# A change to a kernel

A Trainium2 kernel in Tile for eight cores. Each change is traced through the code before it is run; then its result is given, and at the end why.

## The inputs

From the reference program:

~~~python
kernel_name = 'mk_macaron_d2_jaxref_r8_7416b0'
~~~

The reference program's inputs, by name, type and shape, before any split over the cores:

~~~text
L0_attn_x: bfloat16 [4, 1024, 128]
L0_attn_Wq: bfloat16 [128, 128]
L0_attn_bq: bfloat16 [128]
L0_attn_Wk: bfloat16 [128, 128]
L0_attn_bk: bfloat16 [128]
L0_attn_Wv: bfloat16 [128, 128]
L0_attn_bv: bfloat16 [128]
L0_attn_Wo: bfloat16 [128, 128]
L0_attn_bo: bfloat16 [128]
L0_attn_projection: bfloat16 [16, 32, 8]
L0_ffn_expert_sel: bfloat16 [32, 128]
L0_ffn_keys: bfloat16 [32, 128, 64]
L0_ffn_values: bfloat16 [32, 64, 128]
L1_attn_P_q: bfloat16 [16, 128, 64]
L1_attn_P_k: bfloat16 [16, 128, 64]
L1_attn_P_v: bfloat16 [16, 128, 64]
L1_attn_P_o: bfloat16 [16, 128, 64]
L1_ffn_Wg: bfloat16 [128, 8]
L1_ffn_W1: bfloat16 [8, 128, 512]
L1_ffn_b1: bfloat16 [8, 512]
L1_ffn_W2: bfloat16 [8, 512, 128]
L1_ffn_b2: bfloat16 [8, 128]
~~~

## The kernel

This version passes the check below. Parts that the changes do not touch are left out, as marked.

~~~python
import numpy as np
import concourse.bass as bass
import concourse.tile as tile
from concourse import mybir
from concourse.libnrt import PhysicalAddress, get_dma_mask_from_physical, logical_to_physical_core_id
F32 = mybir.dt.float32
F16 = mybir.dt.float16
BF = mybir.dt.bfloat16
ALU = mybir.AluOpType
AF = mybir.ActivationFunctionType
AX = mybir.AxisListType
GROUPS = [list(range(8))]
PAIRS = [[0, 1], [2, 3], [4, 5], [6, 7]]
STOP = 99
def input_shard_spec():
    return {"L0_attn_x": (("core_a", "core_b"), None, None)}
def _tables():
    p = np.arange(128)
    f16 = np.zeros((128, 580), np.float16)
    f16[:, 0:128] = np.eye(128)
    f16[:, 128:256] = p[:, None] < p[None, :]
    f16[:, 256:384] = p[:, None] <= p[None, :]
# ... lines 23 to 47 left out
def kernel(tc, ins, outs):
    nc = tc.nc
    V, S, P, T = nc.vector, nc.scalar, nc.gpsimd, nc.tensor
# ... lines 51 to 61 left out
    with st:
        cp = st.enter_context(tc.sbuf_pool(name="const", bufs=1))
        wk = st.enter_context(tc.sbuf_pool(name="work", bufs=2))
        hp = st.enter_context(tc.sbuf_pool(name="hid", bufs=6))
        def ct(shape, dt, name):
            return cp.tile(shape, dt, name=name)
# ... lines 68 to 77 left out
        ident = c16[:, 0:128]
        LT = c16[:, 128:256]
        bm = c16[:, 384:388]
        hsel = c16[:, 388:452]
        AT = c16[:, 452:580]
# ... lines 83 to 109 left out
        b2 = ct([8, 128], BF, "b2")
# ... lines 111 to 125 left out
        w1r = wk.tile([128, 8, 512], BF, name="d16", bufs=2)
# ... lines 127 to 146 left out
        P.affine_select(out=cmask[:, 0:128], in_=cmask[:, 0:128], pattern=[[-1, 128]], compare_op=ALU.is_ge, fill=-1.0e30, base=0, channel_multiplier=1)
# ... lines 148 to 151 left out
        def prep_w1(e0, e1):
            for e in range(e0, e1):
                for h in range(2):
                    P.tensor_tensor(w1p[:, e, h * 256 : h * 256 + 256], w1[:, e, h * 256 : h * 256 + 256], w1r[:, e, h * 256 : h * 256 + 256], ALU.subtract)
            if e0 == 0:
                P.tensor_copy(b1f[:], b1[:])
            n = 16 * (e1 - e0)
            nc.sync.dma_start(out=w1p[0:1, e0:e1, :].rearrange("o e f -> o (e f)"), in_=b1f[16 * e0 : 16 * e1, :])
        x = ct([128, 4, 128], F32, "xres")
        xin2 = xin[:].rearrange("p (j a) d -> p j a d", a=2)
        mm = T.matmul
        E = mybir.EngineType
        def warm(bank, n):
            for _ in range(n):
                mm(bank, lhsT=tenth[:], rhs=tenth[:].unsqueeze(1).to_broadcast([128, 4, 128]), start=True, stop=True, skip_group_check=True)
        class LN:
            def __init__(self, update=None):
                self.st = wk.tile([128, 4, 6], F32, name="bnst")
                self.mv = wk.tile([128, 4, 2], F32, name="bnmv")
                self.ve = wk.tile([128, 4], F32, name="ve")
                self.rs = wk.tile([128, 4], F32, name="rs")
                if update is None:
                    return
                for h in (0, 2):
                    update(h)
# ... lines 177 to 185 left out
                self.rstd(2)
            def half(self, h, update):
                for j in (h, h + 1):
                    update(j)
                    self.stats(j)
                for j in (h, h + 1):
                    self.aggr(j)
                self.rstd(h)
            def stats(self, j):
                V.bn_stats(self.st[:, j, :], x[:, j, :])
            def aggr(self, j):
                V.bn_aggr(self.mv[:, j, :], self.st[:, j, :])
            def rstd(self, q):
                V.tensor_scalar(self.ve[:, q : q + 2], self.mv[:, q : q + 2, 1], 1e-5, None, ALU.add)
                P.tensor_tensor(self.rs[:, q : q + 2], self.ve[:, q : q + 2], mhalf[:, 0:2], ALU.pow)
        junk = ct([128, 1], F32, "junk")
        def table(func, ln=None):
            S.activation(junk[:], mhalf[:, 0:1] if ln is None else ln.mv[:, 3, 1:2], func, scale=0.0)
        class Transposed:
            def __init__(self, ps, fill, one=False, tag="sm"):
                self.ps, self.fill, self.tag = ps, fill, tag
                self.xn = wk.tile([128, 4, 128], F16, name="xn")
                if one:
                    P.memset(self.xn[:, :, 0:1], 1.0)
                self.xnT = wk.tile([128, 512], F16, name="xnT")
            def half(self, hh):
                pt = self.ps.tile([128, 2, 128], F16, name=self.tag, bufs=2 if self.tag == "sm" else 1)
                for j in (2 * hh, 2 * hh + 1):
                    self.fill(self.xn[:, j, :], j)
                    T.transpose(pt[:, j - 2 * hh, :], self.xn[:, j, :], ident)
                (V.tensor_copy if hh else S.copy)(self.xnT[:, hh * 256 : hh * 256 + 256], pt[:].rearrange("p a b -> p (a b)"))
        def transposed(ps, fill, one=False, tag="sm"):
            t = Transposed(ps, fill, one, tag)
            t.half(0)
            t.half(1)
            return t.xnT
        def normalized(ln, one):
            f = 1 if one else 0
            return lambda o, j: V.tensor_scalar(o[:, f:], x[:, j, f:], ln.mv[:, j, 0:1], ln.rs[:, j : j + 1], ALU.subtract, ALU.mult)
        def layernorm_T(ps, ln, one=False, tag="sm"):
            return transposed(ps, normalized(ln, one), one, tag)
        outv = out[:, :, :].rearrange("b (j a p) d -> b a p j d", a=2, p=128)
        ob = ct([128, 4, 128], BF, "ob")
        fin = {}
        def finish(h):
            if not fin:
                every = wk.tile([128, 8, 512], BF, name="d16", bufs=2)
# ... lines 233 to 247 left out
            with tc.If(pid == 0):
                for r in range(8):
                    src = every[:, r] if r else ob[:, h : h + 2]
                    eng = (nc.sync, nc.scalar)[r % 2] if h else nc.sync
                    eng.dma_start(out=outv[r // 2, r % 2][:, h : h + 2], in_=src)
        eselT = ct([128, 32], F16, "eselT")
        kcol = keys[:].rearrange("d e f -> d (e f)").rearrange("d (p t) -> d t p", t=16)
        def prep_ffn(ps):
            pe = ps.tile([128, 32], BF, name="sm", bufs=2)
            T.transpose(pe[:], esel[:], identb[0:32, 0:32])
            V.tensor_copy(eselT[:], pe[:])
        def ffn0(ps, ln, mid, late):
            xcT = transposed(ps, lambda o, j: V.tensor_scalar(o, x[:, j, :], ln.mv[:, j, 0:1], None, ALU.subtract))
            rs = ln.rs
            rsb = rs[:].unsqueeze(2).to_broadcast([128, 4, 32])
            lg = ps.tile([128, 4, 32], F32, name="sm", bufs=2)
            for j in range(4):
                mm(lg[:, j, :], lhsT=xcT[:, j * 128 : (j + 1) * 128], rhs=eselT[:], start=True, stop=True, skip_group_check=True)
            hs = {}
            def up(t):
                ph = ps.tile([128, 512], F32, name="ph", bufs=4)
                mm(ph[:], lhsT=kcol[:, t, :], rhs=xcT[:], start=True, stop=True)
                r = hp.tile([128, 512], F16, name="r", bufs=16)
                S.activation(r[:], ph[:], AF.Relu)
                hs[t] = r
            up(0)
            up(1)
            lgs = wk.tile([128, 4, 32], F32, name="lgs")
            V.tensor_tensor(lgs[:], lg[:], rsb, ALU.mult)
            th = wk.tile([128, 4, 32], F32, name="th")
            S.activation(th[:], lgs[:], AF.Tanh, scale=0.5)
            mx = wk.tile([128, 4, 8], F32, name="mx")
            msk = wk.tile([128, 4, 32], F32, name="msk")
            gt = wk.tile([128, 4, 128], F16, name="gt")
            gp = ps.tile([128, 4, 128], F16, name="sm", bufs=2)
# ... lines 283 to 301 left out
            g16 = wk.tile([128, 512], F16, name="g16")
            V.tensor_copy(g16[:], gp[:].rearrange("p a b -> p (a b)"))
            y = ps.tile([128, 4, 128], F32, name="y", bufs=1)
            pool_t = (3, 8)
            hh_ = {}
            def gate(t):
                hh_[t] = hp.tile([128, 512], F16, name="h", bufs=8)
                (P if t in pool_t else V).tensor_tensor(hh_[t][:], hs[t][:], g16[:], ALU.mult)
            order = [0, 1, 2, 4, 5, 6, 3, 7, 9, 10, 8, 11, 12, 13, 14, 15]
            def down(k):
                t = order[k]
                for j in range(4):
                    mm(y[:, j, :], lhsT=hh_[t][:, j * 128 : (j + 1) * 128], rhs=vals[:, t, :], start=(k == 0 and j == 0), stop=(k == 15), skip_group_check=True)
# ... lines 315 to 329 left out
            warm(ps.tile([128, 512], F32, name="ph", bufs=4)[:], 8)
# ... lines 331 to 337 left out
        def prep_attn0_pool():
            P.memset(pexp[:], 0.0)
            for g in range(4):
                P.tensor_tensor(
                    pexp[:, g, g * 32 : (g + 1) * 32].rearrange("p (h d) -> p h d", h=4),
                    proj[:, g, :].unsqueeze(1).to_broadcast([128, 4, 8]),
                    bm.unsqueeze(2).to_broadcast([128, 4, 8]),
                    ALU.mult,
                )
        def prep_attn0(ps):
            pp = ps.tile([128, 4, 128], F16, name="ph", bufs=4)
            for g in range(4):
                T.transpose(pp[:, g, :], pexp[:, g, :], ident)
            pw = ps.tile([128, 2, 128], F32, name="pr", bufs=1)
            for i in range(2):
                mm(pw[:, i, :], lhsT=wqkv[:, i * 128 : (i + 1) * 128], rhs=AT, start=True, stop=True, skip_group_check=True)
            S.copy(wT[:, :, 1:128], pw[:, :, 1:128])
            S.copy(Pblk[:], pp[:].rearrange("p a b -> p (a b)"))
        def prep_attn0_late(ps):
            pz = ps.tile([128, 384], F32, name="pr", bufs=1)
            mm(pz[:], lhsT=AT, rhs=wqkv[:], start=True, stop=False)
            mm(pz[:], lhsT=ident[0:1, :], rhs=brow[0:1, 0:3, :], start=False, stop=True)
            for i, W in enumerate((WkP, WqP)):
                pm = ps.tile([128, 512], F32, name="ph", bufs=4)
                mm(pm[:], lhsT=wT[:, 1 - i, :], rhs=Pblk[:], start=True, stop=True)
                S.copy(W[:], pm[:])
            S.copy(wqkvp[:], pz[:])
        def attn0(ps, ln):
            xnT = layernorm_T(ps, ln, True)
            qk32 = wk.tile([128, 4, 256], F32, name="qsq", bufs=1)
            v1 = wk.tile([128, 4, 16, 9], BF, name="v1")
            P.memset(v1[:, :, :, 8:9], 1.0)
            ss = wk.tile([128, 4, 32], F32, name="ss")
            nrm = wk.tile([128, 4, 32], F32, name="nrm")
            rk = wk.tile([128, 4, 16], F32, name="rk")
            vk = wk.tile([128, 4, 16, 9], BF, name="vk")
            nq = wk.tile([128, 4, 16], F16, name="nq")
            kvp = ps.tile([128, 4, 36], F32, name="y", bufs=1)
            kf = []
            def sums(q):
                V.tensor_reduce(ss[:, q, 16:32], qk32[:, q, 128:256].rearrange("p j (h d) -> p j h d", d=8), AX.X, ALU.add)
                S.activation(nrm[:, q, 16:32], ss[:, q, 16:32], AF.Sqrt)
            def recip(q):
                V.tensor_scalar(nrm[:, q, 16:32], nrm[:, q, 16:32], 1e-8, None, ALU.add)
                V.reciprocal(rk[:, q], nrm[:, q, 16:32])
            def scale_v(i):
                V.tensor_tensor(vk[:, i], v1[:, i], rk[:, i, :].unsqueeze(2).to_broadcast([128, 16, 9]), ALU.mult)
            def kv(i):
                for g in range(4):
                    mm(kvp[:, g, :], lhsT=kf[i][:, g * 128 : (g + 1) * 128], rhs=vk[:, i, 4 * g : 4 * g + 4, :], start=(i == 0 and g == 0), stop=False, skip_group_check=True)
                mm(kvp[:].rearrange("p g c -> p (g c)"), lhsT=tenth[:], rhs=v1[:, i], start=False, stop=(i == 3), skip_group_check=True)
            def proj_qkv(j):
                xj = xnT[:, j * 128 : (j + 1) * 128]
                tag = "pr" if j == 2 else "sm"
                pq_ = ps.tile([128, 384], F32, name=tag, bufs=1 if j == 2 else 2)
                mm(pq_[:], lhsT=xj, rhs=wqkvp[:], start=True, stop=True)
                S.activation(qk32[:, j, :], pq_[:, 0:256], AF.Square)
                V.tensor_copy(v1[:, j, :, 0:8], pq_[:, 256:384].rearrange("p (h d) -> p h d", h=16))
            def proj_k(j):
                pk_ = ps.tile([128, 512], F32, name="ph", bufs=4)
                mm(pk_[:], lhsT=xnT[:, j * 128 : (j + 1) * 128], rhs=WkP[:], start=True, stop=True)
                kt = wk.tile([128, 512], F16, name="kf", bufs=4)
                kf.append((kt, pk_))
            def relu_k(j):
                kt, pk_ = kf[j]
                S.activation(kt[:], pk_[:], AF.Relu)
                kf[j] = kt
# ... lines 405 to 424 left out
            kvx = wk.tile([128, 4, 9], F32, name="kvx")
            for h in range(4):
                V.tensor_copy(kvx[32 * h : 32 * h + 32], kvp[32 * h : 32 * h + 32, :, 9 * h : 9 * h + 9])
            kva = wk.tile([128, 8, 36], F32, name="kva")
# ... lines 429 to 435 left out
            for g in range(4):
                pf = ps.tile([128, 512], F32, name="ph", bufs=4)
                mm(pf[:], lhsT=WqP[:, g * 128 : (g + 1) * 128], rhs=xnT[:], start=True, stop=True)
                q_ = wk.tile([128, 512], F16, name="kf", bufs=4)
# ... lines 440 to 443 left out
            pnT = ps.tile([16, 4, 128], F16, name="sm", bufs=2)
            for j in range(4):
                T.transpose(pnT[:, j, :], nq[:, j, :], ident)
            nqT = wk.tile([16, 512], F16, name="nqT")
            V.tensor_copy(nqT[:], pnT[:].rearrange("p a b -> p (a b)"))
            xb = wk.tile([128, 4, 128], F32, name="xb", bufs=1)
            P.tensor_tensor(xb[:], x[:], brow[:, 3, :].unsqueeze(1).to_broadcast([128, 4, 128]), ALU.add)
            prep_w1(4, 8)
            pg = ps.tile([128, 8], F32, name="pr", bufs=1)
# ... lines 453 to 461 left out
            kvs = wk.tile([128, 4, 9], F32, name="kvs")
            base = (pid // 2) * 2
            V.tensor_tensor(
                kvs[:].rearrange("p g c -> p (g c)"),
                kva[:, bass.ds(base, 1), :].rearrange("p a c -> p (a c)"),
                kva[:, bass.ds(base + 1, 1), :].rearrange("p a c -> p (a c)"),
                ALU.add,
            )
            kvb = wk.tile([128, 4, 4, 9], BF, name="kvb")
# ... lines 471 to 473 left out
            kss = ps.tile([16, 144], F32, name="sm", bufs=2)
            for g in range(4):
                mm(kss[:, 36 * g : 36 * g + 36], lhsT=hsel[:, g * 16 : g * 16 + 16], rhs=kvb[:, g].rearrange("p h c -> p (h c)"), start=True, stop=True, skip_group_check=True)
            ks = wk.tile([16, 144], F16, name="ks")
            V.tensor_copy(ks[:], kss[:])
            o4s = []
            for hh in range(2):
                op = ps.tile([128, 2, 144], F32, name="ph", bufs=4)
                for i in range(2):
                    js = slice((2 * hh + i) * 128, (2 * hh + i + 1) * 128)
                    for g in range(4):
                        mm(op[:, i, 36 * g : 36 * g + 36], lhsT=qp[g][:, js], rhs=kvb[:, g].rearrange("p h c -> p (h c)"), start=(g == 0 and i == 0), stop=False, skip_group_check=True)
                o4s.append(op)
            for hh in range(2):
                for i in range(2):
                    js = slice((2 * hh + i) * 128, (2 * hh + i + 1) * 128)
                    mm(o4s[hh][:, i, :], lhsT=nqT[:, js], rhs=ks[:], start=False, stop=True, skip_group_check=True)
            o4s = [o_[:].rearrange("p j (h c) -> p j h c", c=9) for o_ in o4s]
            den = wk.tile([128, 4, 16], F32, name="den")
            o16 = wk.tile([128, 4, 128], F16, name="o16")
            y = ps.tile([128, 4, 128], F32, name="y", bufs=1)
            pts = []
            for hh in range(2):
                q = slice(2 * hh, 2 * hh + 2)
                V.scalar_tensor_tensor(den[:, q], nrm[:, q, 0:16], 1e-6, o4s[hh][:, :, :, 8], ALU.mult, ALU.max)
            for hh in range(2):
                q = slice(2 * hh, 2 * hh + 2)
                V.reciprocal(den[:, q], den[:, q])
            for hh in range(2):
                pt = ps.tile([128, 2, 128], F16, name="sm", bufs=2)
                for j in (2 * hh, 2 * hh + 1):
                    V.tensor_tensor(o16[:, j].rearrange("p (h d) -> p h d", d=8), o4s[hh][:, j - 2 * hh, :, 0:8], den[:, j, :].unsqueeze(2).to_broadcast([128, 16, 8]), ALU.mult)
                    T.transpose(pt[:, j - 2 * hh, :], o16[:, j, :], ident)
                oT = wk.tile([128, 2, 128], F16, name="oT")
                S.copy(oT[:], pt[:])
                pts.append(oT)
            table(AF.Exp)
            for hh in range(2):
                for j in (2 * hh, 2 * hh + 1):
                    mm(y[:, j, :], lhsT=pts[hh][:, j - 2 * hh, :], rhs=wo[:], start=True, stop=True, skip_group_check=True)
            for s_ in range(2):
                for half in range(2):
                    prep_P(ps, "q", "k", M16, 8.0, s_, half, S, "ph", 4)
            warm(ps.tile([128, 512], F32, name="ph", bufs=4)[:], 6)
            return LN(lambda j: V.tensor_tensor(x[:, j, :], y[:, j, :], xb[:, j, :], ALU.add))
        def moe_up(hs, g, ps, xnT, tag, h=None, bufs=2):
            q, e = divmod(g, 8)
            ph = ps.tile([128, 1024], F32, name=tag, bufs=bufs)[:].rearrange("p (c t) -> p c t", c=4)
            for c in range(4):
                mm(ph[:, c, :], lhsT=w1p[:, e, c * 128 : (c + 1) * 128], rhs=xnT[:, q * 256 : q * 256 + 256], start=True, stop=True, skip_group_check=True)
            if h is None:
                h = hp.tile([128, 4, 256], F16, name="gh", bufs=8)[:]
            S.activation(h, ph, AF.Gelu)
            hs[g] = h
        def moe(ps, xnT, hs, end=None):
            last = end is None
            lgp = ps.tile([128, 4, 8], F32, name="sm", bufs=2)
            for j in range(4):
                mm(lgp[:, j, :], lhsT=xnT[:, j * 128 : (j + 1) * 128], rhs=wgp[:], start=True, stop=True, skip_group_check=True)
            lg = wk.tile([128, 4, 8], F32, name="mlg")
            V.tensor_copy(lg[:], lgp[:])
            m1v = wk.tile([128, 4, 1], F32, name="m1v")
            V.tensor_reduce(m1v[:, :, 0], lg[:], AX.X, ALU.max)
            m12 = wk.tile([128, 4, 16], F16, name="m12")
            b8 = [128, 4, 8]
            V.tensor_tensor(m12[:, :, 0:8], lg[:], m1v[:].to_broadcast(b8), ALU.is_equal)
            l2 = wk.tile([128, 4, 8], F32, name="l2")
            V.scalar_tensor_tensor(l2[:], m12[:, :, 0:8], -1.0e30, lg[:], ALU.mult, ALU.add)
            m2v = wk.tile([128, 4, 1], F32, name="m2v")
            V.tensor_reduce(m2v[:, :, 0], l2[:], AX.X, ALU.max)
            V.tensor_tensor(m12[:, :, 8:16], l2[:], m2v[:].to_broadcast(b8), ALU.is_equal)
            cps = ps.tile([16, 4], F32, name="sm", bufs=2)
            for j in range(4):
                mm(cps[:, j : j + 1], lhsT=m12[:, j, :], rhs=ones_c[:], start=True, stop=True, skip_group_check=True)
            cnt = wk.tile([16, 4], F32, name="cnt")
            V.tensor_copy(cnt[:], cps[:])
            call = wk.tile([16, 8, 4], F32, name="call")
            with tc.collective(replica_groups=GROUPS, shared_outs=[call[:]], sems=1) as cc:
                (recv,) = cc.sems
                cc.remote_dma_broadcast_einops(call[:], cnt[:], remote_sem=recv, repeat="R p f -> S p R f")
                cc.wait_inc(recv, 16, acquire=[call[:]])
            ex = wk.tile([128, 4, 9], F32, name="ex")
            V.tensor_tensor(ex[:, :, 0:8], lg[:], m1v[:].to_broadcast(b8), ALU.subtract)
            V.tensor_tensor(ex[:, :, 8:9], m2v[:], m1v[:], ALU.subtract)
            ee = wk.tile([128, 4, 9], F32, name="ee")
            tt = wk.tile([128, 4, 9], F32, name="tt")
            S.activation(tt[:], ex[:], AF.Tanh, scale=0.5)
            rt = wk.tile([128, 4, 9], F32, name="rt")
            V.tensor_scalar(rt[:], tt[:], -1.0, 1.0, ALU.mult, ALU.add)
            V.reciprocal(rt[:], rt[:])
            V.scalar_tensor_tensor(ee[:], tt[:], 1.0, rt[:], ALU.add, ALU.mult)
            se = wk.tile([128, 4, 1], F32, name="se")
            V.tensor_reduce(se[:, :, 0], ee[:, :, 0:8], AX.X, ALU.add)
            de = wk.tile([128, 4, 1], F32, name="de")
            V.scalar_tensor_tensor(de[:], se[:], 1e-9, ee[:, :, 8:9], ALU.mult, ALU.add)
            V.tensor_scalar(de[:], de[:], 1.0, 2.0, ALU.add, ALU.mult)
            g12 = wk.tile([128, 4, 2], F32, name="g12")
            V.reciprocal(g12[:, :, 0:1], de[:])
            V.tensor_tensor(g12[:, :, 1:2], g12[:, :, 0:1], ee[:, :, 8:9], ALU.mult)
            wm = wk.tile([128, 4, 2, 8], F32, name="wm")
            V.tensor_tensor(wm[:], m12[:].rearrange("p j (a e) -> p j a e", a=2), g12[:].unsqueeze(3).to_broadcast([128, 4, 2, 8]), ALU.mult)
            def weights():
                tmp = wk.tile([16, 4, 32], F32, name="ctmp")
                cf = call[:].rearrange("p r j -> p (r j)")
                V.tensor_tensor(tmp[:], per[:, 0:128].rearrange("p (j c) -> p j c", j=4), cf.unsqueeze(1).to_broadcast([16, 4, 32]), ALU.mult)
                off = wk.tile([16, 4], F32, name="coff")
                V.tensor_reduce(off[:], tmp[:], AX.X, ALU.add)
                tot = wk.tile([16, 1], F32, name="ctot")
                V.tensor_reduce(tot[:], cf, AX.X, ALU.add)
                r16 = wk.tile([16, 4, 16], F32, name="r16")
                t16 = wk.tile([16, 16], F32, name="t16")
                V.tensor_scalar(t16[:], per[:, 144:160], tot[:, 0:1], None, ALU.mult)
                for j in range(4):
                    V.scalar_tensor_tensor(r16[:, j, :], per[:, 128:144], off[:, j : j + 1], t16[:], ALU.mult, ALU.add)
                pos = ps.tile([128, 4, 16], F32, name="sm", bufs=2)
                mm(pos[:].rearrange("p a b -> p (a b)"), lhsT=LT, rhs=m12[:].rearrange("p a b -> p (a b)"), start=True, stop=False, skip_group_check=True)
                mm(pos[:].rearrange("p a b -> p (a b)"), lhsT=ones16[:], rhs=r16[:].rearrange("p a b -> p (a b)"), start=False, stop=True, skip_group_check=True)
                kw = wk.tile([128, 4, 16], F32, name="kw")
                V.scalar_tensor_tensor(kw[:], pos[:], 2048.0, wm[:].rearrange("p j a e -> p j (a e)"), ALU.is_lt, ALU.mult)
                wt = wk.tile([128, 4, 8], F32, name="wt")
                V.tensor_tensor(wt[:], kw[:, :, 0:8], kw[:, :, 8:16], ALU.add)
                return wt
            ln = LN()
            nxt = None if last else Transposed(ps, normalized(ln, False))
            def down(g, wt):
                q, e = divmod(g, 8)
                ye = ps.tile([128, 2, 128], F32, name="ye", bufs=2)
                for c in range(4):
                    for i in range(2):
                        mm(ye[:, i, :], lhsT=hs[g][:, c, i * 128 : (i + 1) * 128], rhs=w2[:, e, c, :], start=(c == 0 and i == 0), stop=(c == 3), skip_group_check=True)
                def upd(j, o=None):
                    V.scalar_tensor_tensor(x[:, j, :] if o is None else o, ye[:, j - 2 * q, :], wt[:, j, e : e + 1], x[:, j, :], ALU.mult, ALU.add)
                if e < 7:
                    upd(2 * q)
                    upd(2 * q + 1)
                elif last:
                    for j in (2 * q, 2 * q + 1):
                        upd(j, ob[:, j, :])
                else:
                    ln.half(2 * q, upd)
            more = {}
            def up(g):
                if last and g % 4 == 0:
                    more[0] = wk.tile([128, 4, 1024], F16, name="et", bufs=2)[:].rearrange("p k (c t) -> p k c t", c=4)
                moe_up(hs, g, ps, xnT, "ph", more[0][:, g % 4] if last else None)
            if last:
                for g in range(8, 12):
                    up(g)
            else:
                for g in range(3):
                    up(g)
            wt = weights()
            w16 = wk.tile([128, 4, 8], F16, name="w16")
            V.tensor_copy(w16[:], wt[:])
            pwT = ps.tile([8, 4, 128], F16, name="sm", bufs=2)
            for j in range(4):
                T.transpose(pwT[:, j, :], w16[:, j, :], ident)
            wT8 = wk.tile([8, 4, 128], F16, name="wT8")
            V.tensor_copy(wT8[:], pwT[:])
            pb2 = ps.tile([128, 4, 128], F32, name="sm", bufs=2)
            for j in range(4):
                mm(pb2[:, j, :], lhsT=wT8[:, j, :], rhs=b2[:], start=True, stop=True, skip_group_check=True)
            V.tensor_tensor(x[:], pb2[:], x[:], ALU.add)
            if last:
                for g in range(16):
                    if g < 4:
                        up(12 + g)
                    down(g, wt)
                return
            for g in range(3, 16):
                up(g)
                down(g - 3, wt)
                if g == 12:
                    nxt.half(0)
            return end(lambda g: down(g, wt), nxt, ln)
        M16 = ct([128, 16, 128], F16, "M16")
        W16 = ct([128, 16, 128], F16, "W16")
        dsc = nc.dram_tensor("dsc", [16, 512], F16)
        tr = {}
        def prep_T(ps, nm_, src, half, eng, tag, bufs):
            if half == 0:
                tr[nm_] = ct([128, 8, 128], BF, nm_ + "T")
            tp = ps.tile([128, 4, 128], BF, name=tag, bufs=bufs)
            for i in range(4):
                p_ = half * 4 + i
                T.transpose(tp[:, i, :], src[:, 2 * p_ : 2 * p_ + 2, :].rearrange("p a b -> p (a b)"), identb[:])
            eng(tr[nm_][:, half * 4 : half * 4 + 4, :], tp[:])
        def prep_P(ps, l_, r_, res, c_, s_, half, eng, tag, bufs):
            Mv = res[:].rearrange("d (p s) c -> d p s c", s=2)
            pm = ps.tile([128, 4, 128], F32, name=tag, bufs=bufs)
            for i in range(4):
                p_ = half * 4 + i
                mm(pm[:, i, :], lhsT=tr[l_][64 * s_ : 64 * s_ + 64, p_, :], rhs=tr[r_][64 * s_ : 64 * s_ + 64, p_, :], start=True, stop=True, skip_group_check=True)
            o = Mv[:, half * 4 : half * 4 + 4, s_, :]
            if eng is S:
                S.mul(o, pm[:], c_)
            else:
                V.tensor_scalar(o, pm[:], c_, None, ALU.mult)
        at = {}
        def exchange(q):
            c = slice(256 * q, 256 * q + 256)
            xnT, xo = at["xnT"], at["xo"]
            with tc.collective(replica_groups=GROUPS, shared_outs=[xo[:, c]], sems=1, stream="pair%d" % q) as cc:
                (recv,) = cc.sems
                for arm in tc.SwitchCoreId([mybir.EngineType.Pool], n=128):
                    me = arm.pa
                    peer = PhysicalAddress.from_phys(logical_to_physical_core_id(arm.logical ^ 1, arm.logical // 128))
                    cc.remote_dma(xo[:, c], xnT[:, c], remote_sem=recv, pid=peer.pnc, routing_id=peer.rid, dma_engine_mask=get_dma_mask_from_physical(me.phys, peer.phys))
                cc.wait_inc(recv, 16, acquire=[xo[:, c]])
        zs = {}
        adds = []
        ets = {}
        def zhead(ps, q, h, tag, bufs):
            xnT = at["xnT"]
            pz = ps.tile([128, 512], F32, name=tag, bufs=bufs)[:, 0:256]
            mm(pz, lhsT=M16[:, h, :], rhs=xnT[:, 256 * q : 256 * q + 256], start=True, stop=True)
            zt = wk.tile([128, 256], F16, name="zt", bufs=5)
            on_v = h % 2 == 0 or h == 15 if q else h % 3 < 2
            (V.tensor_copy if on_v else S.copy)(zt[:], pz)
            zs[q, h] = zt
        def rowtile(lg, o, h, j, et):
            w = 128 * (j + 1)
            big = j >= 2
            xnT, xo = at["xnT"], at["xo"]
            zj = zs[j // 2, h][:, (j % 2) * 128 : (j % 2) * 128 + 128]
            mm(lg[:, o - w : o], lhsT=zj, rhs=xnT[:, 0:w], start=True, stop=False, skip_group_check=True)
            mm(lg[:, o : o + w], lhsT=zj, rhs=xo[:, 0:w], start=big, stop=False, skip_group_check=True)
            if j == 0:
                mm(lg[:, o - 128 : o + 128], lhsT=identb[:], rhs=cmask[:], start=False, stop=True, skip_group_check=True)
            else:
                mm(lg[:, o - 128 : o], lhsT=identb[:], rhs=cmask[:, 0:128], start=False, stop=True, skip_group_check=True)
                mm(lg[:, o + w - 128 : o + w], lhsT=identb[:], rhs=cmask[:, 128:256], start=False, stop=True, skip_group_check=True)
            nm = wk.tile([128, 1], F32, name="nm", bufs=8)
            V.tensor_reduce(nm[:], lg[:, o - w : o + w], AX.X, ALU.max, negate=True)
            c = 512 if big else 256
            S.activation(et[:, c - w : c + w], lg[:, o - w : o + w], AF.Exp, bias=nm[:, 0:1], accum_out=at["SS"][:, h, j : j + 1])
        def diag(q, h, e2, split=False):
            dg = wk.tile([128, 2, 128], BF, name="dg", bufs=6)
            if split:
                for i in (1, 0):
                    P.tensor_tensor(dg[:, i], e2[:, i], identb[:], ALU.mult)
            else:
                P.tensor_tensor(dg[:], e2, identb[:].unsqueeze(1).to_broadcast([128, 2, 128]), ALU.mult)
            def add():
                dps = at["dps"]
                for i in (1, 0):
                    j = 2 * q + i
                    mm(dps[:, h, j : j + 1], lhsT=dg[:, i, :], rhs=ones_c[:], start=(q == 0 and h == 0 and i == 1), stop=True, skip_group_check=True)
            adds.append(add)
        def headA(ps, h, tag, ztag, zbufs):
            if h % 4 == 0:
                ets[0] = wk.tile([128, 4, 1024], BF, name="et", bufs=2)[:].rearrange("p k (s c) -> p (k s) c", s=2)
# ... lines 726 to 729 left out
            rowtile(ps.tile([128, 512], F32, name="t1", bufs=3) if tag == "t1" else ps.tile([128, 1024], F32, name=tag, bufs=2), 256, h, 1, et[:, s0 + 1])
            if "dps" in at and h >= 4:
                adds.pop(0)()
            rowtile(ps.tile([128, 512], F32, name="sm", bufs=2), 256, h, 0, et[:, s0])
# ... lines 734 to 736 left out
        def attn1_start(ps, down, nxt, ln):
            at["xnT"] = nxt.xnT
            at["xo"] = wk.tile([128, 512], F16, name="xo")
            at["SS"] = wk.tile([128, 16, 4], F32, name="SS")
            exchange(0)
            with tc.manual_schedule(engines={E.PE, E.Activation, E.DVE, E.Pool}):
# ... lines 743 to 745 left out
                down(14)
                zhead(ps, 0, 1, "sm", 2)
                down(15)
                headA(ps, 0, "ph", "sm", 2)
                nxt.half(1)
                for h in range(1, 4):
                    headA(ps, h, "ph", "sm", 2)
        def attn1(psX):
            exchange(1)
            xnT = at["xnT"]
            SS = at["SS"]
            dbank = psX.tile([128, 512], F32, name="dps", bufs=1)
            at["dps"] = dps = dbank[:, 0:64].rearrange("p (h j) -> p h j", j=4)
            y = [dbank[:, 64:320].rearrange("p (j d) -> p j d", j=2)]
            dd = wk.tile([128, 16, 4], F16, name="dd")
            sx = [hp.tile([128, 512], F16, name="r", bufs=16) for h in range(16)]
            d16 = [wk.tile([128, 16, 256], F16, name="d16", bufs=2) for q in range(2)]
            def ratio(q, h0, h1):
                rS = wk.tile([128, 16, 2], F32, name="rS")
                js = slice(2 * q, 2 * q + 2)
                V.reciprocal(rS[:, h0:h1], SS[:, h0:h1, js])
                V.tensor_tensor(dd[:, h0:h1, js], dps[:, h0:h1, js], rS[:, h0:h1], ALU.mult)
            def turn(q, h0, h1):
                pdT = ps.tile([16, 2, 128], F16, name="lgB", bufs=1)
                for i in range(2):
                    T.transpose(pdT[0 : h1 - h0, i, :], dd[:, h0:h1, 2 * q + i], ident)
                return pdT
            def turned(h0, h1, pdT):
                ddT = wk.tile([16, 256], F16, name="ddT")
                V.tensor_copy(ddT[0 : h1 - h0, :], pdT[0 : h1 - h0].rearrange("p a b -> p (a b)"))
                return ddT
            def spread(q, h0, h1, ddT):
                o = dsc[h0:h1, 256 * q : 256 * q + 256]
                nc.sync.dma_start(out=o, in_=ddT[0 : h1 - h0, :])
                for a_ in range(h0, h1, 8):
                    b_ = min(a_ + 8, h1)
                    nc.sync.dma_start(out=d16[q][:, a_:b_, :], in_=dsc[a_:b_, 256 * q : 256 * q + 256][None].partition_broadcast(128)[:, 0])
            def scale(q, h, eng):
                c = slice(256 * q, 256 * q + 256)
                eng.tensor_tensor(sx[h][:, c], d16[q][:, h, :], xnT[:, c], ALU.mult)
            ydone = [0, 0]
            def out_proj(q, upto):
                if len(y) <= q:
                    y.append(ps.tile([128, 2, 128], F32, name="lgB", bufs=1))
                for h in range(ydone[q], upto):
                    for i in range(2):
                        j = 2 * q + i
                        mm(y[q][:, i, :], lhsT=sx[h][:, j * 128 : (j + 1) * 128], rhs=W16[:, h, :], start=(q == 1 and h == 0 and i == 0), stop=(h == 15), skip_group_check=True)
                ydone[q] = upto
            ln = LN()
            upd = lambda j: V.tensor_tensor(x[:, j, :], y[j // 2][:, j % 2, :], x[:, j, :], ALU.add)
            cut = {8: (0, 7), 12: (7, 11)}
            def headB(h):
                if h % 2 == 0:
                    ets[1] = wk.tile([128, 4, 1024], BF, name="et", bufs=2)
                et = ets[1]
                s0 = 2 * (h % 2)
                lg = ps.tile([128, 1024], F32, name="lgA", bufs=3)
                rowtile(lg, 512, h, 3, et[:, s0 + 1])
                for _ in range(max(len(adds) - 1, 0) if h else 2):
                    adds.pop(0)()
                if h == 2:
                    ratio(0, 0, 16)
                if h in cut:
                    ratio(1, *cut[h])
                if h < 14:
                    zhead(ps, 1, h + 2, "lgB", 1)
                if h == 13:
                    upd(0)
                    upd(1)
                if h == 14:
                    ln.aggr(0)
                    ln.aggr(1)
                    ln.rstd(0)
                lg = ps.tile([128, 1024], F32, name="lgA", bufs=3)
                rowtile(lg, 512, h, 2, et[:, s0])
                if h == 2:
                    spread(0, 0, 16, turned(0, 16, turn(0, 0, 16)))
                if h in cut:
                    spread(1, *cut[h], turned(*cut[h], turn(1, *cut[h])))
                if h == 13:
                    ln.stats(0)
                    ln.stats(1)
                if 5 <= h < 13:
                    scale(0, 2 * (h - 5), P)
                    scale(0, 2 * (h - 5) + 1, P)
                if 13 <= h < 15:
                    for k_ in range(3):
                        scale(1, 3 * (h - 13) + k_, P)
                diag(1, h, et[:, s0 : s0 + 2, 384:512], h == 15)
                if 8 <= h < 13:
                    out_proj(0, (2, 6, 9, 12, 16)[h - 8])
                if h >= 13:
                    warm(ps.tile([128, 512], F32, name="lgB", bufs=1)[:], 2)
            hs = {}
            up = lambda g: moe_up(hs, g, ps, nxt.xnT, "lgA", None, 3)
            everything = {E.PE, E.Activation, E.DVE, E.Pool}
            with tc.psum_pool(name="psE", bufs=1, reuse_waits="tile") as ps:
                with tc.manual_schedule(engines=everything):
                    for h in range(4, 16):
                        headA(ps, h, "t1", "z", 2)
            with tc.psum_pool(name="psF", bufs=1, reuse_waits="tile") as ps, tc.manual_schedule(engines=everything):
                nxt = Transposed(ps, normalized(ln, True), True, "lgB")
                for h in range(16):
                    headB(h)
                table(AF.Gelu)
                while len(adds) > 1:
                    adds.pop(0)()
                ratio(1, 11, 15)
                pT = turn(1, 11, 15)
                nxt.half(0)
                up(0)
                ddT = turned(11, 15, pT)
                pd = ps.tile([128, 1024], F32, name="lgA", bufs=3)
                pds = [pd[:, 256 * i : 256 * i + 256] for i in range(4)]
                def spread_mm(i, ddT, k_, n, start):
                    mm(pds[i], lhsT=rep[0:n, k_ * 128 : (k_ + 1) * 128], rhs=ddT[0:n, :], start=start, stop=True, skip_group_check=True)
                def scale_p(i):
                    V.tensor_tensor(sx[11 + i][:, 256:512], pds[i], xnT[:, 256:512], ALU.mult)
                for i in range(4):
                    spread_mm(i, ddT, i, 4, i % 2 == 0)
                adds.pop(0)()
                scale(1, 6, V)
                scale(1, 7, V)
                scale_p(0)
                ratio(1, 15, 16)
                pT = turn(1, 15, 16)
                out_proj(1, 8)
                up(1)
                scale_p(1)
                ddT = turned(15, 16, pT)
                pds.append(ps.tile([128, 1024], F32, name="lgA", bufs=3)[:, 0:256])
                spread_mm(4, ddT, 0, 1, True)
                scale_p(2)
                scale_p(3)
                for h in range(8, 11):
                    scale(1, h, V)
                scale_p(4)
                out_proj(1, 16)
                up(2)
                ln.half(2, upd)
                for g in range(3, 5):
                    up(g)
                nxt.half(1)
                for g in range(5, 8):
                    up(g)
            return nxt.xnT, hs
        def run():
            with tc.psum_pool(name="psA", bufs=1, reuse_waits="tile") as ps:
                with tc.manual_schedule(engines={E.PE, E.Activation, E.DVE, E.Pool}):
                    warm(ps.tile([128, 512], F32, name="ph", bufs=4)[:], 10)
                    ln = LN(lambda j: V.tensor_copy(x[:, j, :], xin2[:, j, bass.ds(par, 1), :].rearrange("p a d -> p (a d)")))
                    prep_ffn(ps)
                    prep_attn0_pool()
                    P.tensor_copy(wT[:, :, 0], bcol[:])
                    def late():
                        prep_attn0_late(ps)
                        table(AF.Sqrt)
                    ln = ffn0(ps, ln, lambda: prep_attn0(ps), late)
                if STOP <= 1:
                    return
                with tc.manual_schedule(engines={E.PE, E.Activation, E.DVE}):
                    ln = attn0(ps, ln)
                    if STOP <= 2:
                        return
                def late():
                    table(AF.Gelu)
                    for s_ in range(2):
                        for half in range(2):
                            prep_P(ps, "v", "o", W16, 1.0, s_, half, S, "ph", 4)
                with tc.manual_schedule(engines={E.PE, E.Activation, E.DVE, E.Pool}):
                    ln = ffn0(ps, ln, lambda: None, late)
                    xnT = layernorm_T(ps, ln, True)
                if STOP <= 3:
                    return
            with tc.psum_pool(name="psD", bufs=1, reuse_waits="tile") as ps:
                moe(ps, xnT, {}, lambda down, nxt, ln: attn1_start(ps, down, nxt, ln))
                if STOP <= 4:
                    return
            with tc.psum_pool(name="psX", bufs=1, reuse_waits="tile") as ps:
                xnT, hs = attn1(ps)
                if STOP <= 5:
                    return
            with tc.psum_pool(name="psG", bufs=1, reuse_waits="tile") as ps:
                moe(ps, xnT, hs)
        run()
        if STOP < 99:
            V.tensor_copy(ob[:], x[:])
        finish(0)
        finish(2)
~~~

## The check

Each version is built for the chip and then run in the instruction-level simulator with its race detector on. The run must end, and the outputs must be finite and agree with the reference within bounds. A version can fail by a data race, a semaphore race, a deadlock, NaN or inf, wrong values, a read of memory that it has not written, or a refusal by the build. The simulator fills memory that was never written with NaN and refuses most reads of bytes that still belong to an earlier tile. Tile gives a tile its slot at its first write; tiles of one tag take their slots in the order in which the code first writes them, while other ready work may be reordered; a deadlock over slots is found when the kernel is built.

## Change 1, to the kernel above

~~~diff
--- before.py
+++ after.py
@@ -208,12 +208,12 @@
                 if one:
                     P.memset(self.xn[:, :, 0:1], 1.0)
                 self.xnT = wk.tile([128, 512], F16, name="xnT")
-            def half(self, hh):
+            def half(self, hh, eng=None):
                 pt = self.ps.tile([128, 2, 128], F16, name=self.tag, bufs=2 if self.tag == "sm" else 1)
                 for j in (2 * hh, 2 * hh + 1):
                     self.fill(self.xn[:, j, :], j)
                     T.transpose(pt[:, j - 2 * hh, :], self.xn[:, j, :], ident)
-                (V.tensor_copy if hh else S.copy)(self.xnT[:, hh * 256 : hh * 256 + 256], pt[:].rearrange("p a b -> p (a b)"))
+                (eng or (V.tensor_copy if hh else S.copy))(self.xnT[:, hh * 256 : hh * 256 + 256], pt[:].rearrange("p a b -> p (a b)"))
         def transposed(ps, fill, one=False, tag="sm"):
             t = Transposed(ps, fill, one, tag)
             t.half(0)
@@ -525,9 +525,8 @@
                 h = hp.tile([128, 4, 256], F16, name="gh", bufs=8)[:]
             S.activation(h, ph, AF.Gelu)
             hs[g] = h
-        def moe(ps, xnT, hs, end=None):
-            last = end is None
-            lgp = ps.tile([128, 4, 8], F32, name="sm", bufs=2)
+        def route(ps, xnT, tag="sm", bufs=2, between=lambda: None):
+            lgp = ps.tile([128, 4, 8], F32, name=tag, bufs=bufs)
             for j in range(4):
                 mm(lgp[:, j, :], lhsT=xnT[:, j * 128 : (j + 1) * 128], rhs=wgp[:], start=True, stop=True, skip_group_check=True)
             lg = wk.tile([128, 4, 8], F32, name="mlg")
@@ -542,11 +541,17 @@
             m2v = wk.tile([128, 4, 1], F32, name="m2v")
             V.tensor_reduce(m2v[:, :, 0], l2[:], AX.X, ALU.max)
             V.tensor_tensor(m12[:, :, 8:16], l2[:], m2v[:].to_broadcast(b8), ALU.is_equal)
-            cps = ps.tile([16, 4], F32, name="sm", bufs=2)
+            between()
+            cps = ps.tile([16, 4], F32, name=tag, bufs=bufs)
             for j in range(4):
                 mm(cps[:, j : j + 1], lhsT=m12[:, j, :], rhs=ones_c[:], start=True, stop=True, skip_group_check=True)
             cnt = wk.tile([16, 4], F32, name="cnt")
             V.tensor_copy(cnt[:], cps[:])
+            return lg, m1v, m2v, m12, cnt
+        def moe(ps, xnT, hs, end=None, rt_=None):
+            last = end is None
+            lg, m1v, m2v, m12, cnt = rt_ or route(ps, xnT)
+            b8 = [128, 4, 8]
             call = wk.tile([16, 8, 4], F32, name="call")
             with tc.collective(replica_groups=GROUPS, shared_outs=[call[:]], sems=1) as cc:
                 (recv,) = cc.sems
@@ -623,26 +628,31 @@
                 for g in range(3):
                     up(g)
             wt = weights()
-            w16 = wk.tile([128, 4, 8], F16, name="w16")
-            V.tensor_copy(w16[:], wt[:])
-            pwT = ps.tile([8, 4, 128], F16, name="sm", bufs=2)
-            for j in range(4):
-                T.transpose(pwT[:, j, :], w16[:, j, :], ident)
-            wT8 = wk.tile([8, 4, 128], F16, name="wT8")
-            V.tensor_copy(wT8[:], pwT[:])
-            pb2 = ps.tile([128, 4, 128], F32, name="sm", bufs=2)
-            for j in range(4):
-                mm(pb2[:, j, :], lhsT=wT8[:, j, :], rhs=b2[:], start=True, stop=True, skip_group_check=True)
-            V.tensor_tensor(x[:], pb2[:], x[:], ALU.add)
+            def bias():
+                w16 = wk.tile([128, 4, 8], F16, name="w16")
+                V.tensor_copy(w16[:], wt[:])
+                pwT = ps.tile([8, 4, 128], F16, name="sm", bufs=2)
+                for j in range(4):
+                    T.transpose(pwT[:, j, :], w16[:, j, :], ident)
+                wT8 = wk.tile([8, 4, 128], F16, name="wT8")
+                V.tensor_copy(wT8[:], pwT[:])
+                pb2 = ps.tile([128, 4, 128], F32, name="sm", bufs=2)
+                for j in range(4):
+                    mm(pb2[:, j, :], lhsT=wT8[:, j, :], rhs=b2[:], start=True, stop=True, skip_group_check=True)
+                V.tensor_tensor(x[:], pb2[:], x[:], ALU.add)
             if last:
                 for g in range(16):
                     if g < 4:
                         up(12 + g)
                     down(g, wt)
+                    if g == 3:
+                        bias()
                 return
             for g in range(3, 16):
                 up(g)
                 down(g - 3, wt)
+                if g == 4:
+                    bias()
                 if g == 12:
                     nxt.half(0)
             return end(lambda g: down(g, wt), nxt, ln)
@@ -804,39 +814,40 @@
                 rowtile(lg, 512, h, 3, et[:, s0 + 1])
                 for _ in range(max(len(adds) - 1, 0) if h else 2):
                     adds.pop(0)()
-                if h == 2:
-                    ratio(0, 0, 16)
-                if h in cut:
-                    ratio(1, *cut[h])
+                if h == 3:
+                    spread(0, 0, 16, turned(0, 16, turn(0, 0, 16)))
+                if h - 1 in cut:
+                    c_ = cut[h - 1]
+                    spread(1, *c_, turned(*c_, turn(1, *c_)))
                 if h < 14:
                     zhead(ps, 1, h + 2, "lgB", 1)
-                if h == 13:
+                if h == 14:
                     upd(0)
                     upd(1)
-                if h == 14:
+                if h == 15:
                     ln.aggr(0)
                     ln.aggr(1)
                     ln.rstd(0)
                 lg = ps.tile([128, 1024], F32, name="lgA", bufs=3)
                 rowtile(lg, 512, h, 2, et[:, s0])
                 if h == 2:
-                    spread(0, 0, 16, turned(0, 16, turn(0, 0, 16)))
+                    ratio(0, 0, 16)
                 if h in cut:
-                    spread(1, *cut[h], turned(*cut[h], turn(1, *cut[h])))
-                if h == 13:
+                    ratio(1, *cut[h])
+                if h == 14:
                     ln.stats(0)
                     ln.stats(1)
-                if 5 <= h < 13:
-                    scale(0, 2 * (h - 5), P)
-                    scale(0, 2 * (h - 5) + 1, P)
-                if 13 <= h < 15:
-                    for k_ in range(3):
-                        scale(1, 3 * (h - 13) + k_, P)
+                if 6 <= h < 14:
+                    scale(0, 2 * (h - 6), P)
+                    scale(0, 2 * (h - 6) + 1, P)
+                if h == 14:
+                    for k_ in range(4):
+                        scale(1, k_, P)
                 diag(1, h, et[:, s0 : s0 + 2, 384:512], h == 15)
-                if 8 <= h < 13:
-                    out_proj(0, (2, 6, 9, 12, 16)[h - 8])
+                if 8 <= h < 14:
+                    out_proj(0, (2, 4, 7, 10, 13, 16)[h - 8])
                 if h >= 13:
-                    warm(ps.tile([128, 512], F32, name="lgB", bufs=1)[:], 2)
+                    warm(ps.tile([128, 512], F32, name="lgB", bufs=1)[:], 2 if h < 15 else 4)
             hs = {}
             up = lambda g: moe_up(hs, g, ps, nxt.xnT, "lgA", None, 3)
             everything = {E.PE, E.Activation, E.DVE, E.Pool}
@@ -853,9 +864,10 @@
                     adds.pop(0)()
                 ratio(1, 11, 15)
                 pT = turn(1, 11, 15)
-                nxt.half(0)
+                ddT = turned(11, 15, pT)
+                nxt.half(0, V.tensor_copy)
+                warm(ps.tile([128, 512], F32, name="lgB", bufs=1)[:], 2)
                 up(0)
-                ddT = turned(11, 15, pT)
                 pd = ps.tile([128, 1024], F32, name="lgA", bufs=3)
                 pds = [pd[:, 256 * i : 256 * i + 256] for i in range(4)]
                 def spread_mm(i, ddT, k_, n, start):
@@ -865,8 +877,8 @@
                 for i in range(4):
                     spread_mm(i, ddT, i, 4, i % 2 == 0)
                 adds.pop(0)()
-                scale(1, 6, V)
-                scale(1, 7, V)
+                for h in range(4, 8):
+                    scale(1, h, V)
                 scale_p(0)
                 ratio(1, 15, 16)
                 pT = turn(1, 15, 16)
@@ -887,9 +899,10 @@
                 for g in range(3, 5):
                     up(g)
                 nxt.half(1)
-                for g in range(5, 8):
-                    up(g)
-            return nxt.xnT, hs
+                rt_ = route(ps, nxt.xnT, "lgB", 1, lambda: up(5))
+                up(6)
+                up(7)
+            return nxt.xnT, hs, rt_
         def run():
             with tc.psum_pool(name="psA", bufs=1, reuse_waits="tile") as ps:
                 with tc.manual_schedule(engines={E.PE, E.Activation, E.DVE, E.Pool}):
@@ -923,11 +936,11 @@
                 if STOP <= 4:
                     return
             with tc.psum_pool(name="psX", bufs=1, reuse_waits="tile") as ps:
-                xnT, hs = attn1(ps)
+                xnT, hs, rt_ = attn1(ps)
                 if STOP <= 5:
                     return
             with tc.psum_pool(name="psG", bufs=1, reuse_waits="tile") as ps:
-                moe(ps, xnT, hs)
+                moe(ps, xnT, hs, None, rt_)
         run()
         if STOP < 99:
             V.tensor_copy(ob[:], x[:])
~~~

### Trace

1. Hunks in order.
 - `Transposed.half` gains `eng=None`, which picks the PSUM-to-`xnT` copy. It touches the tag in `self.tag`.
 - The head of `moe` becomes `route(ps, xnT, tag, bufs, between)`. It holds PSUM tiles `lgp` and `cps`, and work tiles `mlg`, `m1v`, `m12`, `l2`, `m2v`, `cnt`. `moe` gains `rt_`.
 - The b2 block becomes `bias()`, run after down(3) when `last`, else after `down(1)`. It touches `sm`, `w16`, `wT8` and `x`.
 - `headB`: ratio, turn/spread, `upd`, stats/aggr, scale and out_proj move to later places or heads. It touches `lgB`, `dbank`, `d16`, `sx`, `dd`.
 - The tail of attn1: `turned` comes before `nxt.half(0, V.tensor_copy)`, a `warm` is added, and scales 4..7 go to V.
 - `route` is called in psF with tag `lgB`, and its results pass through `run` to the last `moe`.

2. `half`. `(eng or (V.tensor_copy if hh else S.copy))`: old callers pass one argument and get the old engine. VectorE may read PSUM at any dtype aligned to the element, as the Trainium skill states on the PSUM page. The F16 copy into SBUF is legal.

3. `route` names. `b8` stays in the body of `route` (an unchanged line after `m12`) and is set again in `moe`, where `ex` uses it. `lg, m1v, m2v, m12, cnt` are all returned, and `moe` reads exactly these. `l2`, `lgp` and `cps` have no later reader. `rt_ or route(ps, xnT)`: a tuple of five is true, and no tile is tested for truth. The local `rt` in `moe` is a different name.

4. Does a returned tile outlive its pool? All five come from `wk`, which is open for the whole kernel. Only `lgp` and `cps` are in psF, and both are read by V copies inside it. Each `wk` tag has two slots and two uses, one per `moe`, so the second use holds its own slot.

5. `bias`. When `last`, the loop runs g=0: up(12), down(0); g=3: up(15), down(3), `bias()`. The first write to `ob` is at g=7: `upd(j, ob[:, j, :])` reads `x[:, j]`, which by then has the bias. At g=15 the same holds for j=2,3. When not last: g=3 gives down(0), g=4 gives down(1) and then bias, and g=10 gives down(7) with `ln.half(0, upd)`. The bias is in `x` before any statistics. Only the order of the fp32 additions changes. `wt` is bound before `bias` is called.

6. Could `bias` create a slot cycle? Its `sm` tiles come after `pos` and before `nxt.half(0)` at g=12, the same tag order as before. The `upd` of down(2) waits on x from `bias`, and holds a `ye` slot. `bias` needs `wt`, `x` as the earlier `upd`s leave it, and slots for `w16`, `wT8` and `sm`, and the earlier `sm` readers are V copies and `kw`. Nothing in `bias` waits on a later `ye`. The `gh` ring of eight has up(8) needing down(0), which precedes it. No cycle there.

7. The adds queue. headA 0..3 run before dps exists; heads 4..15 pop one each. Part of headA is left out; by the printed pops, and one diag per head, four remain. headB 0 pops two and pushes one, giving 3. Head 1 pops two: q=0 is finished, one remains, and the push makes 2. Head 2 pops q1h0. So `ratio(0, 0, 16)` at h=2 follows every q=0 add. At h=8 the pop is q1h6, and `ratio(1, 0, 7)` needs 0..6. At h=12 the pop is h10, and the cut (7,11) needs 7..10. After the loop 14 is popped, and ratio(1,11,15) needs 11..14. All are in order.

8. turn/spread one head later. h=3: turn(0) reads `dd` written at h=2. `h - 1 in cut` parses as `(h - 1) in cut`, true at 9 and 13. In `lgB` (one slot) pdT is written by PE and read by V in `turned`, then `zhead` takes the slot; its reader is on V or S. V meets `turned` before the zhead copy, and PE turn before the zhead matmul. Each wait points backward in the code.

9. d16 reads. d16[0] is filled at h=3, first read at h=6. d16[1][0..6] is filled at h=9 and [7..10] at h=13. `scale(1, k_, P)` for k=0..3 runs at h=14; V takes 4..7, then 8..10; `scale_p` covers 11..15. That is sixteen heads with no gap. Before `out_proj(1, 8)`, heads 0..7 are scaled. The first writes of the two d16 tiles keep the order q0, q1.

10. out_proj(0). Scales: h=6 gives 0,1; h=7 2,3; h=8 4,5; h=9 6,7; h=10 8,9; h=11 10,11; h=12 12,13; h=13 14,15. Uptos 2, 4, 7, 10, 13, 16 at h=8..13. The tightest is h=12: head 12 is scaled in the same call, ahead of out_proj in the text, so the wait is on an earlier instruction. At 13 heads 13..15 are used, and 14, 15 are scaled just before. Complete.

11. `upd(0)` at h=14 reads y[0], finished by `out_proj(0, 16)` at h=13. Stats come at the end of h=14, aggr and `rstd(0)` at h=15, `nxt.half(0)` after the loop. Is a PSUM collision possible on `dbank`, where PE still adds dps columns while V reads y[0]? Both are in one tile, and accesses of two engines to one bank of a tensor are serialized by the generated waits. That closes it.

12. has_written in `dbank`. out_proj(0) uses start=False throughout, relying on the one start at `q == 0 and h == 0 and i == 1`, which clears the bank's bits. Adds use start=False later, each column written once. Moving out_proj later adds no second start into this bank, so the sums in y[0] survive.

13. The tail, tag `lgB`. Order: warm, pT (11..15), `turned` reads it on V, pt of half(0) read by V, warm, then turn(15,16), then y[1] in out_proj(1,8). The y[1] write precedes `turned(15, 16, pT)` in the text: does PE wait for ever? V reaches `turned` after scale(1,4..7), scale_p(0), ratio and `scale_p(1)`. These need d16, pds and the last add, all ahead of out_proj on PE. V is therefore not behind the blocked matmul and frees the slot. The added scale(1,4) and (1,5) need only DMA data.

14. half(0) on V: the fills are on V, transposes on PE, the copy on V; `up(0)` reads `xnT` columns 0..255 after it. The added warm takes `lgB` after that copy. No later instruction of V is needed to release it.

15. `route` in psF. y[1] is last read by `ln.half(2, upd)`, then pt of half(1), then lgp, `between()` with up(5), then cps. lgp is read by the V copy into `lg` before cps. All 512 `xnT` columns are written by the two halves, and column 0 of `xn` by the P memset. up(5) uses lgA with three slots, freed by Gelu. [16,4] and [128,4,8] F32 outputs fit one bank; 3×2 lgA banks + lgB + dps are 8. The collective in `moe` still follows the `cnt` write.

16. Forecast. No step reached a fault. The riskiest new access is the second router's `lgp` in the single `lgB` slot just after `nxt.half(1)`. It closes on `V.tensor_copy` of that half and on `V.tensor_copy(lg[:], lgp[:])`, which precedes cps. Left-out lines of headA and finish are untouched by the diff. The version should pass.

Verdict before the run: it passes the check (chance of passing: 85 in 100).

### Result

The version passed the check.

## Why change 1 passed

A near version deadlocked:

~~~text
concourse.bass_interp.DeadlockException: Deadlock detected!
Tile lgB_2677 (needed by I-2679, InstMatmult from kernel.py::215) is waiting for a slot of tag 'lgB' (without tag= or offset=, a tile's tag is its name) of pool 'psF' (bufs=1); all of that tag's slots are held by lgB_2674.
If the tiles on a line above must be live at the same time, raise bufs= for their tag or give some of them another tag.
Core 0, ins I-2681, InstMatmult from kernel.py::215 deadlocked waiting for instruction I-2679, InstMatmult from kernel.py::215 to start in instruction I-2681
[cut]
~~~

From that version to this one:

~~~diff
--- before.py
+++ after.py
@@ -865,8 +865,8 @@
                 ratio(1, 11, 15)
                 pT = turn(1, 11, 15)
+                ddT = turned(11, 15, pT)
                 nxt.half(0, V.tensor_copy)
                 warm(ps.tile([128, 512], F32, name="lgB", bufs=1)[:], 2)
                 up(0)
-                ddT = turned(11, 15, pT)
                 pd = ps.tile([128, 1024], F32, name="lgA", bufs=3)
                 pds = [pd[:, 256 * i : 256 * i + 256] for i in range(4)]
~~~

The place that could break most easily is the tail of psF, where the tag `lgB` has one slot (`bufs=1`). `pT = turn(1, 11, 15)` holds that slot until its reader, the V copy inside `turned`, is done. The next `lgB` tile is `pt` in `nxt.half(0, V.tensor_copy)`. In this version `ddT = turned(11, 15, pT)` stands between them, so the reader that frees the slot comes before the instructions that need it.

In the near version `turned` came after `nxt.half(0, V.tensor_copy)`, the warm and `up(0)`. The V copy of `pt` waits for PE's transposes, the transposes wait for the slot, and the slot waits for `turned`, which is behind that copy on V in a manually scheduled block. The message shows an `lgB` tile of `psF` waiting for a slot held by another `lgB` tile. By the line numbers of the first hunk of the change, line 215 is the `T.transpose` in `half`, so the waiting tile is a `pt`. The holder's number is three lower, which fits `pT` followed by its two transposes, and moving `pT`'s reader `turned` up is all that differs in the version that passed.

The kernel before the change had the same late `turned`, but `half(0)` copied with `S.copy`, so V could go on to `turned` once the fills were done. Moving that copy to V made the earlier `turned` necessary. The rule comes from the code's order and the message.

On a chip. No chip run of this version is shown, and a pass in the simulator leaves that open.

The trace in hindsight. The forecast was right. Step 13 decided it, with "`turned` reads it on V" before "pt of half(0) read by V"; step 14 adds that the copy is on V. Neither says that the copy's move to V is what made the early `turned` necessary, and step 16 names `lgp` after `nxt.half(1)` as riskiest, a later use of the same one-slot tag.

Step 7 rests on an assumption that it states, at "by the printed pops, and one diag per head, four remain ... headB 0 pops two and pushes one, giving 3": sixteen diags less twelve pops do give four, so the count holds only if the left-out lines of headA call diag once per head. That is not an error. Step 10 is false at "The tightest is h=12": at h=13 `out_proj(0, 16)` uses heads 14 and 15, both scaled in that same call, and head 15 by the last scale before it. The order there is still right, so its conclusion stands.

To carry over. When a PSUM-to-SBUF copy moves to another engine under manual scheduling, check for a one-slot tag whose previous tile is freed by a later instruction on that engine; that reader must come before the copy, unless `bufs=` for the tag is raised or one of the tiles gets another tag.
